# Graph attention, feed-forward layers, top-16 attention and multi-head attention

A Trainium2 kernel in raw Bass, and a series of changes to it. Each change is traced through the code, then its result is given.

The kernel works on batch elements in pairs, one per slot, with a set of SBUF buffers and PSUM banks for each slot. Every engine runs its own list of stages inside one block: the tensor engine transposes and multiplies into the `work` and `acc` banks, the scalar engine evacuates banks and takes the exponentials, the vector engine does masks, leaky ReLU, top-16 selection and normalisation, GPSIMD does reciprocal square roots and affine steps, and the sync queue moves data. `Events` numbers each increment within a batch, so that `value` gives the semaphore count at which a given step is done. Stages on different engines, and dependent instructions on one engine, are ordered by waits on these counts. On the vector engine a `mark()` memset or a `hold` increment stands between some waits and the instruction they guard.

## The inputs

The reference program's inputs, by name, type and shape:

~~~text
x: float32 [16, 512, 256]
adj: int32 [16, 512, 512]
L0_gnn_w: float32 [256, 256]
L0_gnn_a1: float32 [256, 1]
L0_gnn_a2: float32 [256, 1]
L1_gnn_attn_w: float32 [3, 512]
L1_gnn_attn_b: float32 [3]
L1_gnn_W1: float32 [3, 256, 1024]
L1_gnn_b1: float32 [3, 1024]
L1_gnn_W2: float32 [3, 1024, 256]
L1_gnn_b2: float32 [3, 256]
L1_gnn_g1: float32 [3, 256]
L1_gnn_beta1: float32 [3, 256]
L1_gnn_g2: float32 [3, 256]
L1_gnn_beta2: float32 [3, 256]
L2_gnn_W: float32 [256, 256]
L2_gnn_a: float32 [512, 1]
L3_gnn_Wq: float32 [256, 256]
L3_gnn_Wk: float32 [256, 256]
L3_gnn_Wv: float32 [256, 256]
L3_gnn_Wo: float32 [256, 256]
~~~

## The kernel

This version passes the check below. Parts that the changes do not touch are left out, as marked.

~~~python
from contextlib import ExitStack
import itertools
import concourse.bass as bass
from concourse import mybir
F32 = mybir.dt.float32
BF16 = mybir.dt.bfloat16
F32R = mybir.dt.float32r
I32 = mybir.dt.int32
ALU = mybir.AluOpType
ACT = mybir.ActivationFunctionType
P = 128
MASKED = 1e30
LOWEST = -3e38
HIGHEST = 3e38
EPS = 1e-5
TOPK = 16
ALPHA = {"L0": 0.1, "L1.0": 0.2, "L1.1": 0.2, "L1.2": 0.2, "L2": 0.2}
SLOTS = 2
class Batch:
    def __init__(self, it, ahead):
        self.it, self.ahead = it, ahead
    def times(self, count, plus=0):
        return self.it * count + (self.ahead * count + plus)
    def next(self):
        return Batch(self.it, self.ahead + 1)
    def is_number(self, number):
        return isinstance(self.it, int) and self.it + self.ahead == number
class Events:
    def __init__(self, sems, events, first=0):
        self.sems, self.first, self.places, total = sems, first, {}, 0
        for key, count in events:
            self.places.setdefault(key, []).extend(range(total, total + count))
            total += count
        self.per_batch = total
    def index(self, key, n=0):
        return self.places[key][n]
    def value(self, it, key, n=0):
        return it.times(self.per_batch, self.first + self.places[key][n] + 1)
def build(nc, x, adj, w0, a01, a02, attn_w, attn_b, w1, b1, w2, b2, g1, beta1, g2, beta2,
          w2g, a2g, wq, wk, wv, wo, out):
    B, N, D = x.shape
    L, _, F = w1.shape
    NT = N // P
    DC = D // P
    FC = F // P
    FQ = FC // 4
    HN = N // 2
    HT = NT // 2
    NH = 8
    DK = D // NH
    HPC = P // DK
    DA = D + 2
    PAIRS = B // SLOTS
    L1K = [f"L1.{l}" for l in range(L)]
    GRAPH = ["L0", "L2"]
    ATT = ["L0"] + L1K + ["L2"]
    QUADS = [(m, half, i) for m in range(DC) for half in range(2) for i in range(HT)]
    NQ = len(QUADS)
    NK = HPC * NQ
    GROUPS = 2 * DC
    HALF = [
# ... lines 62 to 116 left out
    FILLERS = {("L3", "v1"): 12}
# ... lines 118 to 129 left out
    with ExitStack() as ctx:
        def sb(name, shape, dt=F32):
            return ctx.enter_context(nc.sbuf_tensor(name, shape, dt))
        def pair(name, shape, dt=F32):
            return [sb(f"{name}_{s}", shape, dt) for s in range(SLOTS)]
        def sem(name):
            return ctx.enter_context(nc.semaphore(name))
        def signal(name, events, first=0):
            return Events([sem(f"{name}_{s}") for s in range(SLOTS)], events, first)
# ... lines 139 to 162 left out
        HX = pair("HX", [P, NT, D])
        X = pair("X", [P, NT, D])
        X1 = pair("X1", [P, NT, D])
        R = pair("R", [P, NT, D])
        XT = pair("XT", [P, DC, N])
        V = pair("V", [P, NT, DA])
        T = pair("T", [P, NT, N])
        PT = pair("PT", [P, NT, N])
# ... lines 171 to 199 left out
        def weight_tile(s, t):
            return rows_of((HX[s] if t < HT else X[s])[:])[:, t % HT, :]
        work = [[ctx.enter_context(nc.psum_tensor(f"work_{s}_{i}", [P, N], F32)) for i in range(2)]
                for s in range(SLOTS)]
        acc = [[ctx.enter_context(nc.psum_tensor(f"acc_{s}_{i}", [P, HT, D], F32)) for i in range(2)]
# ... lines 205 to 207 left out
        WEIGHTS = ["L0"] + L1K + ["L2"]
        loaded = {k: sem(f"loaded_{k.replace('.', '_')}") for k in WEIGHTS}
        folded = {k: sem(f"folded_{k.replace('.', '_')}") for k in WEIGHTS}
        consts = sem("consts")
        held = {engine: sem(f"held_{engine}") for engine in ("vector", "sync", "gpsimd")}
# ... lines 213 to 225 left out
        uses += [("rden 1", 2)]
        turn = Events(None, uses)
        assert turn.per_batch % 2 == 0
        per_bank = turn.per_batch // 2
# ... lines 230 to 250 left out
        summed = signal("summed", [(k, NT) for k in ATT])
        max_done = signal("max_done", [(k, NT) for k in ATT])
        neg_row_ready = signal("neg_row_ready", [("L2", NT)])
        edge_step = signal("edge_step", [("L0", 2)])
        topk_step = signal("topk_step", [("L2", 3 * NT)])
        lrelu_done = signal("lrelu_done", [(k, NT) for k in ATT])
        row_summed = signal("row_summed", [(k, 2 * NT) for k in L1K[1:]])
        scored = signal("scored", [(k, 2) for k in L1K[1:]])
# ... lines 259 to 263 left out
        norms += [(L1K[-1] + " x", 1), ("L1", 1)] * 2 + [("L2", 2), ("L3", 2)]
        sum_ready = signal("sum_ready", norms)
        stats_ready = signal("stats_ready", norms)
        mean_ready = signal("mean_ready", norms)
        var_ready = signal("var_ready", norms)
        rstd_ready = signal("rstd_ready", norms)
        normed = signal("normed", norms)
        affines = [(k + c, 2) for k in L1K for c in (" h", " x")][:-1]
        affine_half = signal("affine_half", affines)
        affine_done = signal("affine_done", affines)
        first_normed = signal("first_normed", [("L3", 1)])
        x1_shifted = signal("x1_shifted", [("L1", 1)])
        marked = sb("marked", [P, 16], BF16)
        def hold(eng, name="vector"):
            eng.sem_inc(held[name], 1)
        class Use:
            def __init__(self, s, it, key, n=0):
                i = turn.index(key, n)
                self.bank = work[s][i % 2]
                self.filled, self.evacuated = filled[s][i % 2], evacuated[s][i % 2]
                self.turn = it.times(per_bank, i // 2 + 1)
        class HeadUse:
            def __init__(self, s, it, place, name):
                if place < 2:
                    self.bank = flat(acc[s][place])
# ... lines 289 to 297 left out
        def tiles(half):
            return range(half * HT, (half + 1) * HT)
        def half_rows(half):
            return slice(half * HT, (half + 1) * HT)
        SOURCE = {"L0": HX, "L1.0": X1, "L1.1": X, "L1.2": X, "L2": X1, "L3": X1}
        MADE_BY = {"L1.0": "L0", "L2": "L1", "L3": "L2"}
# ... lines 304 to 316 left out
        N_LOADS = {"L0": 3, "L2": 2 + 4} | {k: 2 + 5 + 4 for k in L1K}
        N_LOADS[L1K[0]] += 2 * DC
        N_CONSTS = 8
        N_FOLDED = {"L0": 2 * DC + 1, "L2": 2 * DC} | {L1K[0]: 4} | {k: 7 for k in L1K[1:]}
        block = ctx.enter_context(nc.Block())
        @block.sync
        def _(sp):
# ... lines 324 to 331 left out
            def load_x(s, it):
                sp.dma_start(HX[s][:], x[it.times(SLOTS, s)].rearrange("(t p) d -> p t d", p=P)).then_inc(x_in.sems[s], 16)
            def row(src):
                return src.rearrange("(o d) one -> o (d one)", o=1)
            for s in range(SLOTS):
                sp.sem_inc(sent.sems[s], 32)
            load_x(0, Batch(0, 0))
            load("L0", w0_sb[:, :, 0:D], w0.rearrange("(c p) n -> p c n", p=P))
            load("L0", PT2[:, 0, 0, 0:D], row(a01).broadcast_to([P, D]))
            load("L0", PT2[:, 0, 1, 0:D], row(a02).broadcast_to([P, D]))
            for l, key in enumerate(L1K):
                if l == 0:
# ... lines 344 to 373 left out
                def stage(s, it, key):
                    sp.wait_ge(normed.sems[s], normed.value(it, "L3", half))
                    hold(sp, "sync")
                    there = out[it.times(SLOTS, s)].rearrange("(t p) d -> p t d", p=P)
                    sp.dma_start(there[:, half_rows(half), :], X[s][:, half_rows(half), :]).then_inc(sent.sems[s], 16)
# ... lines 379 to 388 left out
        def _(pool):
# ... lines 390 to 408 left out
            def wait_weights(key):
                pool.wait_ge(loaded[key], 16 * N_LOADS[key])
                hold(pool, "gpsimd")
                pool.wait_ge(folded[key], N_FOLDED[key])
                hold(pool, "gpsimd")
            def rsqrt(s, it, key, half):
# ... lines 415 to 428 left out
                def stage(s, it, key):
                    rsqrt(s, it, key + " h" if key in L1K else key, half)
                return stage
            def h_affine(half):
                def stage(s, it, key):
                    if key in L1K:
                        affine(s, it, key + " h", half, R[s], g1_sb, c1_sb)
                return stage
            def after_xsum(half):
                def stage(s, it, key):
                    rsqrt(s, it, key + " x", half)
                return stage
            def after_x(half):
                def stage(s, it, key):
                    if key == L1K[-1]:
                        rsqrt(s, it, "L1", half)
                return stage
            def x_affine(half):
                def stage(s, it, key):
                    if key == L1K[-1]:
                        return
                    if key == L1K[0] and half == 0:
                        pool.wait_ge(sent.sems[s], it.times(32, 32))
                        hold(pool, "gpsimd")
                    pool.wait_ge(scored.sems[s], scored.value(it, L1K[L1K.index(key) + 1], half))
                    hold(pool, "gpsimd")
                    affine(s, it, key + " x", half, X[s], g2_sb, beta2_sb)
                    if key == L1K[0] and half == 1:
# ... lines 457 to 460 left out
            def load_next(s, it, key):
                if it.is_number(PAIRS - 1):
                    return
                pool.wait_ge(max_done.sems[s], max_done.value(it, L1K[-1], NT - 1))
                hold(pool, "gpsimd")
                load_adj(s, it.next())
            stages = {"load": load_next, "sum0": after_sum(0), "sum1": after_sum(1), "ha0": h_affine(0), "ha1": h_affine(1),
                      "xsum0": after_xsum(0), "xsum1": after_xsum(1), "xnorm0": after_x(0), "xnorm1": after_x(1), "xa0": x_affine(0), "xa1": x_affine(1),
# ... lines 469 to 475 left out
        def _(dve):
            def fold_sources(w, a, first):
                for c in range(DC):
                    for half in range(2):
                        last = dve.tensor_tensor_reduce(PT2[:, 2 + half, first + c, :], w[:, c, 0:D], a[half], 1.0, 0.0,
                                                        ALU.mult, ALU.add, w[:, c, D + half:D + half + 1])
                        last.then_inc(folded["L0" if w is w0_sb else "L2"], 1)
            def wait_weights(key):
                dve.wait_ge(loaded[key], 16 * N_LOADS[key])
                hold(dve)
                if key == "L0":
                    fold_sources(w0_sb, [PT2[:, 0, half, 0:D] for half in range(2)], 0)
                    dve.wait_ge(folded[key], 2 * DC)
                    dve.tensor_scalar(w0_sb[:, :, D], w0_sb[:, :, D], -1.0, None, ALU.mult).then_inc(folded[key], 1)
                elif key == "L2":
                    fold_sources(wg_sb, [PT2[:, 0, 2 + half, :] for half in range(2)], DC)
                else:
                    l = L1K.index(key)
                    dve.tensor_tensor(c1_sb[:, l], c1_sb[:, l], PT2[:, 1, l, 0:D], ALU.add).then_inc(folded[key], 1)
                    bias = PT2[:, 1, 3, l:l + 1].broadcast_to([P, NT])
                    if l == 0:
                        dve.tensor_scalar(aw_sb[:, :, 0], aw_sb[:, :, 0], -1.0, None, ALU.mult).then_inc(folded[key], 1)
                        dve.memset(ab_sb[:, l], 0.0).then_inc(folded[key], 1)
                        dve.wait_ge(folded[key], 3)
                        dve.tensor_scalar(ab_sb[:, l, :, 0], bias, -1.0, None, ALU.mult).then_inc(folded[key], 1)
                    else:
                        row = awr_sb[:, l - 1]
                        shifts = PT2[:, 1, 3, 2 * P - 2 * l:2 * P - 2 * l + 2]
                        dve.tensor_scalar(row[:, 0], row[:, 0], -1.0, None, ALU.mult).then_inc(folded[key], 1)
                        dve.wait_ge(folded[key], 2)
                        hold(dve)
                        for k in range(2):
                            dve.tensor_tensor_reduce(PT2[:, 2 + k, l - 1, :], row[:, k], beta2_sb[:, l - 1], 1.0, 0.0, ALU.mult, ALU.add,
                                                     shifts[:, k:k + 1]).then_inc(folded[key], 1)
                        dve.wait_ge(folded[key], 4)
                        dve.tensor_tensor(row, row, g2_sb[:, l - 1:l].broadcast_to([P, 2, D]), ALU.mult).then_inc(folded[key], 1)
                        dve.tensor_tensor(ab_sb[:, l, :, 0], shifts[:, 0:1].broadcast_to([P, NT]), bias, ALU.subtract)\
                            .then_inc(folded[key], 1)
                        dve.tensor_copy(ab_sb[:, l, :, 1], shifts[:, 1:2].broadcast_to([P, NT])).then_inc(folded[key], 1)
                    dve.wait_ge(folded[key], N_FOLDED[key])
            places = itertools.cycle(range(16))
            def mark():
                at = next(places)
                dve.memset(marked[:, at:at + 1], 0.0)
            dve.wait_ge(consts, N_CONSTS)
            for s in range(SLOTS):
                dve.memset(den[s][:], 0.0).then_inc(evacuated[s][0], 1)
                dve.memset(rden[s][:], 0.0).then_inc(evacuated[s][1], 1)
                dve.memset(edge_nan[s][:], 0.0).then_inc(acc_evacuated[0].sems[s], 1)
                dve.memset(has_edge[s][:], 0.0).then_inc(acc_evacuated[1].sems[s], 1)
            def make_masks(s, it, key):
                dve.wait_ge(adj_in.sems[s], adj_in.value(it, "L0", 15))
                dve.tensor_scalar(pos0[s][:], pos1[s][:], 0.0, MASKED, ALU.is_equal, ALU.mult).then_inc(masked.sems[s], 1)
                dve.wait_ge(masked.sems[s], masked.value(it, "L0", 0))
                dve.tensor_copy(pos1[s][:], pos0[s][:]).then_inc(masked.sems[s], 1)
                dve.wait_ge(masked.sems[s], masked.value(it, "L0", 1))
                for t in range(NT):
                    last = dve.tensor_tensor(pos1[s][:, t, t * P:(t + 1) * P], pos0[s][:, t, t * P:(t + 1) * P],
                                             no_diag[:], ALU.mult)
                last.then_inc(masked.sems[s], 1)
                dve.wait_ge(masked.sems[s], masked.value(it, "L0", 2))
            def x_transposed(half):
                def stage(s, it, key):
                    cols = slice(0, N) if half is None else slice(half * HN, (half + 1) * HN)
                    u = Use(s, it, f"xT {key}" if half is None else f"xT{half} {key}", 1)
                    dve.wait_ge(u.filled, u.turn)
                    there, here = XT[s][:, 1, cols], u.bank[:, 0:cols.stop - cols.start]
                    dve.tensor_copy(there, here).then_inc(u.evacuated, 1)
                return stage
            def scores_of_x(s, it, key):
                u = Use(s, it, f"s {key}")
                dve.wait_ge(u.filled, u.turn)
                dve.tensor_tensor(s12[s][:], u.bank[:, 0:NT * 2].rearrange("p (t k) -> p t k", k=2),
                                  ab_sb[:, L1K.index(key)], ALU.add).then_inc(u.evacuated, 1)
            def scores_of_rows(half):
                def stage(s, it, key):
                    l = L1K.index(key)
                    dve.wait_ge(normed.sems[s], normed.value(it, L1K[l - 1] + " x", half))
                    mark()
                    for t in tiles(half):
                        for k in range(2):
                            dve.tensor_tensor_reduce(T[s][:, t, k * D:(k + 1) * D], HX[s][:, t, :], awr_sb[:, l - 1, k], 1.0,
                                                     0.0, ALU.mult, ALU.add, row_sums(s)[:, t, k:k + 1])\
                                .then_inc(row_summed.sems[s], 1)
                    dve.wait_ge(row_summed.sems[s], row_summed.value(it, key, (half + 1) * 2 * HT - 1))
                    at = half_rows(half)
                    dve.tensor_tensor(s12[s][:, at, :], row_sums(s)[:, at, :], ab_sb[:, l, at, :], ALU.add)\
                        .then_inc(scored.sems[s], 1)
                return stage
            def leaky_relu(half):
                def stage(s, it, key):
                    pos = pos1 if key in L1K else pos0
                    for t in tiles(half):
                        dve.wait_ge(summed.sems[s], summed.value(it, key, t))
                        mark()
                        if key == "L2":
                            dve.tensor_tensor_reduce(T[s][:, t, :], T[s][:, t, :], pos[s][:, t, :], 1.0, LOWEST,
                                                     ALU.subtract, ALU.max, row_max[s][:, t:t + 1]).then_inc(max_done.sems[s], 1)
                        else:
                            dve.tensor_tensor_reduce(T[s][:, t, :], T[s][:, t, :], pos[s][:, t, :], 1.0, HIGHEST,
                                                     ALU.add, ALU.min, neg_row[s][:, t:t + 1]).then_inc(max_done.sems[s], 1)
                    for t in tiles(half):
                        dve.wait_ge(max_done.sems[s], max_done.value(it, key, t))
                        if key == "L2":
                            dve.tensor_scalar(neg_row[s][:, t:t + 1], row_max[s][:, t:t + 1], -1.0, None, ALU.mult)\
                                .then_inc(neg_row_ready.sems[s], 1)
                        dve.scalar_tensor_tensor(T[s][:, t, :], T[s][:, t, :], ALPHA[key], T[s][:, t, :], ALU.mult,
                                                 ALU.max if key == "L2" else ALU.min).then_inc(lrelu_done.sems[s], 1)
                        if key == "L2":
                            dve.wait_ge(neg_row_ready.sems[s], neg_row_ready.value(it, key, t))
                            mark()
                        dve.scalar_tensor_tensor(neg_max[s][:, t:t + 1], neg_row[s][:, t:t + 1], ALPHA[key],
                                                 neg_row[s][:, t:t + 1], ALU.mult, ALU.min).then_inc(neg_max_ready.sems[s], 1)
                    if key == "L0" and half == 1:
                        edges(s, it)
                return stage
            def edges(s, it):
                dve.tensor_scalar(has_edge[s][:], neg_row[s][:], 0.5 * MASKED, None, ALU.is_lt)\
                    .then_inc(edge_step.sems[s], 1)
                dve.wait_ge(edge_step.sems[s], edge_step.value(it, "L0", 0))
                dve.reciprocal(edge_nan[s][:], has_edge[s][:]).then_inc(edge_step.sems[s], 1)
                dve.wait_ge(edge_step.sems[s], edge_step.value(it, "L0", 1))
                dve.tensor_tensor(edge_nan[s][:], edge_nan[s][:], has_edge[s][:], ALU.mult)
            def topk(t):
                def stage(s, it, key):
                    left = XT[s][:, t % DC, :]
                    dve.wait_ge(lrelu_done.sems[s], lrelu_done.value(it, key, t))
                    mark()
                    dve.max(top[s][:, t, 0:8], T[s][:, t, :]).then_inc(topk_step.sems[s], 1)
                    dve.wait_ge(topk_step.sems[s], topk_step.value(it, "L2", 3 * t))
                    mark()
                    dve.match_replace(left, top[s][:, t, 0:8], T[s][:, t, :], LOWEST).then_inc(topk_step.sems[s], 1)
                    dve.wait_ge(topk_step.sems[s], topk_step.value(it, "L2", 3 * t + 1))
                    mark()
                    dve.max(top[s][:, t, 8:16], left).then_inc(topk_step.sems[s], 1)
                return stage
            def keep(t):
                def stage(s, it, key):
                    dve.wait_ge(topk_step.sems[s], topk_step.value(it, "L2", 3 * t + 2))
                    mark()
                    dve.wait_ge(exp_done.sems[s], exp_done.value(it, key, t))
                    dve.scalar_tensor_tensor(T[s][:, t, :], T[s][:, t, :], top[s][:, t, TOPK - 1:TOPK],
                                             weight_tile(s, t), ALU.is_ge, ALU.mult).then_inc(kept.sems[s], 1)
                return stage
            def weights_transposed(t):
                def stage(s, it, key):
                    if t % HT == HT - 1:
                        half = t // HT
                        at = half_rows(half)
                        dve.wait_ge(exp_done.sems[s], exp_done.value(it, key, t))
                        dve.reciprocal(rden[s][:, at], den[s][:, at]).then_inc(rden_ready.sems[s], 1)
                    if t % 2:
                        u = Use(s, it, f"pT {key}", t)
                        dve.wait_ge(u.filled, u.turn)
                        dve.tensor_copy(PT[s][:, :, t * P:(t + 1) * P], u.bank[:].rearrange("p (j n) -> p j n", j=NT))\
                            .then_inc(u.evacuated, 1)
                return stage
            def statistics(s, it, key, half):
                dve.wait_ge(sum_ready.sems[s], sum_ready.value(it, key, half))
                for t in tiles(half):
                    last = dve.bn_stats(stats[s][:, t, :], R[s][:, t, :])
                last.then_inc(stats_ready.sems[s], 1)
                dve.wait_ge(stats_ready.sems[s], stats_ready.value(it, key, half))
                mark()
                for t in tiles(half):
                    last = dve.bn_aggr(mean_var[s][:, t, :], stats[s][:, t, :])
                last.then_inc(mean_ready.sems[s], 1)
                dve.wait_ge(mean_ready.sems[s], mean_ready.value(it, key, half))
                at = half_rows(half)
                dve.tensor_scalar(var_eps[s][:, at], mean_var[s][:, at, 1], EPS, None, ALU.add).then_inc(var_ready.sems[s], 1)
            def normalize(s, it, key, half, dst):
                dve.wait_ge(rstd_ready.sems[s], rstd_ready.value(it, key, half))
                for t in tiles(half):
                    last = dve.tensor_scalar(dst[:, t, :], R[s][:, t, :], mean_var[s][:, t, 0:1], rstd[s][:, t:t + 1],
                                             ALU.subtract, ALU.mult)
                last.then_inc(normed.sems[s], 1)
            def aggregated(half):
                def stage(s, it, key):
                    at = half_rows(half)
                    if key in L1K:
                        if key in L1K[1:]:
# ... lines 657 to 659 left out
                        for t in tiles(half):
                            last = dve.scalar_tensor_tensor(R[s][:, t, :], acc[s][half][:, t % HT, :], rden[s][:, t:t + 1],
                                                            SOURCE[key][s][:, t, :], ALU.mult, ALU.add)
                        last.then_inc(sum_ready.sems[s], 1)
                        statistics(s, it, key + " h", half)
                        dve.sem_inc(acc_evacuated[half].sems[s], 1)
                    else:
                        dve.wait_ge(acc_evacuated[half].sems[s], acc_evacuated[half].value(it, key))
                        dve.scalar_tensor_tensor(R[s][:, at, :], T[s][:, at, 0:D], 1.0, R[s][:, at, :], ALU.min, ALU.add)\
                            .then_inc(elu_done.sems[s], 1)
                        dve.wait_ge(elu_done.sems[s], elu_done.value(it, key, half))
                        dve.scalar_tensor_tensor(R[s][:, at, :], R[s][:, at, :], -1.0, SOURCE[key][s][:, at, :], ALU.add, ALU.add)\
                            .then_inc(sum_ready.sems[s], 1)
                        statistics(s, it, key, half)
                return stage
            def norm(half):
                def stage(s, it, key):
                    if key in L1K:
                        normalize(s, it, key + " h", half, HX[s])
                    else:
                        normalize(s, it, key, half, X[s] if key == "L3" else X1[s])
                return stage
            def h_transposed(half):
                def stage(s, it, key):
                    l = L1K.index(key)
                    u = Use(s, it, f"hT{half} {key}", 1)
                    dve.wait_ge(u.filled, u.turn)
                    dve.tensor_scalar(XT[s][:, 1, half * HN:(half + 1) * HN], u.bank[:, 0:HN], g1t_sb[:, l, 1:2],
                                      beta1t_sb[:, l, 1:2], ALU.mult, ALU.add).then_inc(u.evacuated, 1)
                return stage
            def after_ffn(half):
                def stage(s, it, key):
                    at = half_rows(half)
                    dve.wait_ge(affine_done.sems[s], affine_done.value(it, key + " h", half))
                    dve.wait_ge(acc_filled[half].sems[s], acc_filled[half].value(it, key + " ffn"))
                    dve.tensor_tensor(R[s][:, at, :], acc[s][half][:], R[s][:, at, :], ALU.add).then_inc(sum_ready.sems[s], 1)
                    statistics(s, it, key + " x", half)
                    dve.sem_inc(acc_evacuated[half].sems[s], 1)
                return stage
            def x_norm(half):
                def stage(s, it, key):
# ... lines 701 to 704 left out
                    for t in tiles(half):
                        last = dve.scalar_tensor_tensor(HX[s][:, t, :], R[s][:, t, :], mean_var[s][:, t, 0:1],
                                                        g2_sb[:, L - 1, :], ALU.subtract, ALU.mult)
                    last.then_inc(normed.sems[s], 1)
                    dve.wait_ge(x1_shifted.sems[s], x1_shifted.value(it, "L1"))
                    dve.wait_ge(normed.sems[s], normed.value(it, key + " x", half))
                    for t in tiles(half):
                        last = dve.scalar_tensor_tensor(R[s][:, t, :], HX[s][:, t, :], rstd[s][:, t:t + 1],
                                                        X1[s][:, t, :], ALU.mult, ALU.add)
                    last.then_inc(sum_ready.sems[s], 1)
                    statistics(s, it, "L1", half)
                return stage
            def keys(m):
                def stage(s, it, key):
                    u = Use(s, it, "k L3", m)
                    dve.wait_ge(u.filled, u.turn)
                    dve.tensor_copy(k_sb[s][:, m, :], u.bank[:]).then_inc(u.evacuated, 1)
                return stage
            def head_scores(q, part):
                m, half, i = QUADS[q]
                def stage(s, it, key):
                    for r in range(2 * part, 2 * part + 2):
                        n = HPC * q + r
                        use = HeadUse(s, it, r, f"scores {q}")
                        dve.wait_ge(use.filled, use.filled_at)
                        mark()
                        dve.tensor_tensor_reduce(score_tile(s, n), use.bank, pos0[s][:, half * HT + i, :], 1.0, HIGHEST,
                                                 ALU.add, ALU.min, head_min[s][:, n:n + 1]).then_inc(use.evacuated, 1)
                return stage
            def head_transposed(n):
                q, r = n // HPC, n % HPC
                m, half, i = QUADS[q]
                def stage(s, it, key):
                    use = HeadUse(s, it, place_of(q, r), f"pT {q}")
                    dve.wait_ge(use.filled, use.filled_at)
                    dve.tensor_copy(PT2[:, r, :, i * P:(i + 1) * P], use.bank.rearrange("p (j n) -> p j n", j=NT))\
                        .then_inc(use.evacuated, 1)
                return stage
            def heads_reciprocal(m):
                def stage(s, it, key):
                    dve.wait_ge(exp_done.sems[s], exp_done.value(it, "heads", (m + 1) * NK // DC - 1))
                    dve.reciprocal(rden3[s][:, m], den3[s][:, m]).then_inc(rden_ready.sems[s], 1)
                return stage
            def heads_normed(s, it, key):
# ... lines 749 to 751 left out
                dve.wait_ge(outputs.evacuated, outputs.done)
                dve.tensor_tensor(XT[s][:, 1, 0:HN], XT[s][:, 1, 0:HN], last.bank[:, 0:HN], ALU.mult)\
                    .then_inc(first_normed.sems[s], 1)
                use = HeadUse(s, it, 0, "rden 0")
                dve.wait_ge(use.filled, use.filled_at)
                dve.tensor_tensor(XT[s][:, 0, :], XT[s][:, 0, :], use.bank, ALU.mult).then_inc(use.evacuated, 1)
            def last_normed(s, it, key):
                use = HeadUse(s, it, 1, f"outputs {GROUPS - 1}")
# ... lines 760 to 762 left out
                dve.scalar_tensor_tensor(XT[s][:, 1, HN:N], use.bank[:, 0:HN], 0.0, chunks(R[s][:])[:, 1, HN:N],
                                         ALU.max, ALU.mult).then_inc(use.evacuated, 1)
            def after_proj(half):
                def stage(s, it, key):
                    dve.wait_ge(acc_filled[half].sems[s], acc_filled[half].value(it, "L3"))
                    for t in tiles(half):
                        last = dve.scalar_tensor_tensor(R[s][:, t, :], X1[s][:, t, :], edge_nan[s][:, t:t + 1],
                                                        acc[s][half][:, t % HT, :], ALU.mult, ALU.add)
                    last.then_inc(sum_ready.sems[s], 1)
                    statistics(s, it, "L3", half)
                    dve.sem_inc(acc_evacuated[half].sems[s], 1)
                return stage
            stages = {"masks": make_masks, "xT": x_transposed(None), "xT0": x_transposed(0), "xT1": x_transposed(1),
                      "s": scores_of_x, "sx0": scores_of_rows(0), "sx1": scores_of_rows(1), "mx0": leaky_relu(0), "mx1": leaky_relu(1),
                      "sum0": aggregated(0), "sum1": aggregated(1), "norm0": norm(0), "norm1": norm(1),
# ... lines 778 to 792 left out
        def _(act):
            def wait_weights(key):
                act.wait_ge(loaded[key], 16 * N_LOADS[key])
                act.wait_ge(folded[key], N_FOLDED[key])
            def x_transposed(half):
                def stage(s, it, key):
                    cols = slice(0, N) if half is None else slice(half * HN, (half + 1) * HN)
                    u = Use(s, it, f"xT {key}" if half is None else f"xT{half} {key}", 0)
                    act.wait_ge(u.filled, u.turn)
                    there, here = XT[s][:, 0, cols], u.bank[:, 0:cols.stop - cols.start]
                    act.activation(there, here, ACT.Copy).then_inc(u.evacuated, 1)
                return stage
            def projected(half):
                def stage(s, it, key):
                    for t in tiles(half):
                        u = Use(s, it, "v L0", t) if key == "L0" else Use(s, it, f"v{half} {key}", t % HT)
                        act.wait_ge(u.filled, u.turn)
                        w = D if key == "L3" else DA
                        act.activation(V[s][:, t, 0:w], u.bank[:, 0:w], ACT.Copy).then_inc(u.evacuated, 1)
                return stage
            def sums(half):
                def stage(s, it, key):
                    u = Use(s, it, f"bc {key}")
                    act.wait_ge(u.filled, u.turn)
                    for t in tiles(half):
                        last = act.activation(T[s][:, t, :], u.bank[:], ACT.Identity, bias=target_score(s, key, t),
                                              scale=1.0 if key == "L2" else -1.0)
                        last.then_inc(summed.sems[s], 1)
                    if half == 1:
                        act.wait_ge(summed.sems[s], summed.value(it, key, NT - 1))
                        act.sem_inc(u.evacuated, 1)
                return stage
            def exp(half):
                def stage(s, it, key):
                    for t in tiles(half):
                        to = weight_tile(s, t) if key == "L2" else T[s][:, t, :]
                        act.wait_ge(lrelu_done.sems[s], lrelu_done.value(it, key, t))
                        act.wait_ge(neg_max_ready.sems[s], neg_max_ready.value(it, key, t))
                        act.activation(to, T[s][:, t, :], ACT.Exp, bias=neg_max[s][:, t:t + 1], scale=1.0 if key == "L2" else -1.0,
                                       accum_out=den[s][:, t:t + 1]).then_inc(exp_done.sems[s], 1)
                return stage
            def weights_transposed(t):
                def stage(s, it, key):
                    u = Use(s, it, f"pT {key}", t)
                    act.wait_ge(u.filled, u.turn)
                    act.activation(PT[s][:, :, t * P:(t + 1) * P], u.bank[:].rearrange("p (j n) -> p j n", j=NT), ACT.Copy)\
                        .then_inc(u.evacuated, 1)
                return stage
            def elu_parts(half):
                def stage(s, it, key):
                    if key in L1K:
                        return
                    act.wait_ge(rden_ready.sems[s], rden_ready.value(it, key, half))
                    act.wait_ge(acc_filled[half].sems[s], acc_filled[half].value(it, key))
                    for t in tiles(half):
                        act.activation(R[s][:, t, :], acc[s][half][:, t % HT, :], ACT.Relu, scale=rden[s][:, t:t + 1])
                    for t in tiles(half):
                        last = act.activation(T[s][:, t, 0:D], acc[s][half][:, t % HT, :], ACT.Exp, scale=rden[s][:, t:t + 1])
                    last.then_inc(acc_evacuated[half].sems[s], 1)
                return stage
            def h_transposed(half):
                def stage(s, it, key):
                    l = L1K.index(key)
                    u = Use(s, it, f"hT{half} {key}", 0)
                    act.wait_ge(u.filled, u.turn)
                    act.activation(XT[s][:, 0, half * HN:(half + 1) * HN], u.bank[:, 0:HN], ACT.Identity,
                                   scale=g1t_sb[:, l, 0:1], bias=beta1t_sb[:, l, 0:1]).then_inc(u.evacuated, 1)
                return stage
            def gelu(half, quarter):
                def stage(s, it, key):
                    l = L1K.index(key)
                    for f in range(quarter * FQ, (quarter + 1) * FQ):
                        u = Use(s, it, f"g{half} {key}", f)
                        act.wait_ge(u.filled, u.turn)
                        act.activation(gT[s][:, f, :], u.bank[:, 0:HN], ACT.Gelu, bias=b1_sb[:, l, f:f + 1]).then_inc(u.evacuated, 1)
                return stage
            def queries(m):
                def stage(s, it, key):
                    u = Use(s, it, "q L3", m)
                    act.wait_ge(u.filled, u.turn)
                    act.activation(q_sb[s][:, m, :], u.bank[:], ACT.Copy, scale=-float(DK) ** -0.5).then_inc(u.evacuated, 1)
# ... lines 874 to 877 left out
                def stage(s, it, key):
                    use = HeadUse(s, it, r, f"scores {q}")
                    act.wait_ge(use.evacuated, use.done)
                    z = score_tile(s, n)
                    act.activation(z, z, ACT.Exp, bias=head_min[s][:, n:n + 1], scale=-1.0,
                                   accum_out=den3[s][:, m, half * HT + i, r:r + 1]).then_inc(exp_done.sems[s], 1)
# ... lines 884 to 887 left out
                def stage(s, it, key):
                    use = HeadUse(s, it, place_of(q, r), f"pT {q}")
                    act.wait_ge(use.filled, use.filled_at)
                    act.activation(PT2[:, r, :, i * P:(i + 1) * P], use.bank.rearrange("p (j n) -> p j n", j=NT), ACT.Copy)\
                        .then_inc(use.evacuated, 1)
# ... lines 893 to 895 left out
                def stage(s, it, key):
                    use = HeadUse(s, it, 0, f"outputs {g}")
                    act.wait_ge(use.filled, use.filled_at)
                    act.activation(XT[s][:, m, half * HN:(half + 1) * HN], use.bank[:, 0:HN], ACT.Relu).then_inc(use.evacuated, 1)
                return stage
            def rden_transposed(m):
                def stage(s, it, key):
                    use = HeadUse(s, it, 1, "rdenT 0") if m == 0 else HeadUse(s, it, 2, "rden 1")
                    act.wait_ge(use.filled, use.filled_at)
                    act.activation(T[s][0:HPC, m, :], use.bank[0:HPC, :], ACT.Copy).then_inc(use.evacuated, 1)
# ... lines 906 to 926 left out
        def _(pe):
            pe.wait_ge(consts, N_CONSTS)
            def wait_weights(key):
                pe.wait_ge(loaded[key], 16 * N_LOADS[key])
                pe.wait_ge(folded[key], N_FOLDED[key])
            def fill_in(bank, stage, key):
                for _ in range(FILLERS.get((key, stage), 0)):
# ... lines 934 to 947 left out
                def stage(s, it, key):
                    if key == "L0":
                        pe.wait_ge(x_in.sems[s], x_in.value(it, "L0", 15))
                        transpose_tiles(s, it, "xT L0", HX[s], range(NT))
                    else:
                        fill_in_ahead(s, it, f"xT{half} {key}", f"xT{half}", key)
                        pe.wait_ge(normed.sems[s], normed.value(it, MADE_BY[key], half))
                        transpose_tiles(s, it, f"xT{half} {key}", X1[s], tiles(half))
# ... lines 956 to 1030 left out
                def stage(s, it, key):
                    fill_in_ahead(s, it, f"hT{half} {key}", f"hT{half}", key)
                    pe.wait_ge(normed.sems[s], normed.value(it, key + " h", half))
                    transpose_tiles(s, it, f"hT{half} {key}", HX[s], tiles(half))
# ... lines 1035 to 1096 left out
                def stage(s, it, key):
                    use = HeadUse(s, it, place_of(q, r), f"pT {q}")
                    pe.wait_ge(exp_done.sems[s], exp_done.value(it, "heads", n))
                    pe.wait_ge(use.evacuated, use.free)
                    for j in range(NT):
                        last = pe.transpose(use.bank[:, j * P:(j + 1) * P], score_tile(s, n)[:, j * P:(j + 1) * P], ident[:])
                    last.then_inc(use.filled, 1)
# ... lines 1104 to 1122 left out
                def stage(s, it, key):
                    use = HeadUse(s, it, 1, "rdenT 0") if m == 0 else HeadUse(s, it, 2, "rden 1")
                    pe.wait_ge(rden_ready.sems[s], rden_ready.value(it, f"m{m}"))
                    pe.wait_ge(use.evacuated, use.free)
                    for t in range(NT):
                        last = pe.transpose(use.bank[0:HPC, t * P:(t + 1) * P], rden3[s][:, m, t, :], ident[:])
                    last.then_inc(use.filled, 1)
                return stage
            def rden_broadcast(m):
                def stage(s, it, key):
                    rows = HeadUse(s, it, 1, "rdenT 0") if m == 0 else HeadUse(s, it, 2, "rden 1")
                    pe.wait_ge(rows.evacuated, rows.done)
                    use = HeadUse(s, it, 0, "rden 0") if m == 0 else HeadUse(s, it, 3, "rden 1")
                    pe.wait_ge(use.evacuated, use.free)
                    pe.matmul(use.bank, head_rows[:], T[s][0:HPC, m, :], start=True, stop=True).then_inc(use.filled, 1)
                return stage
            def proj(half):
                def stage(s, it, key):
                    pe.wait_ge(acc_evacuated[half].sems[s], acc_evacuated[half].value(it, "L3") - 1)
                    for t in tiles(half):
                        for c in range(DC):
                            last = pe.matmul(acc[s][half][:, t % HT, :], XT[s][:, c, t * P:(t + 1) * P], wo_sb[:, c, :],
                                             start=(c == 0 and t % HT == 0), stop=(c == DC - 1), skip_group_check=True)
                    last.then_inc(acc_filled[half].sems[s], 1)
# ... lines 1147 to 1163 left out
_INS = ["x", "adj", "L0_gnn_w", "L0_gnn_a1", "L0_gnn_a2", "L1_gnn_attn_w", "L1_gnn_attn_b", "L1_gnn_W1",
        "L1_gnn_b1", "L1_gnn_W2", "L1_gnn_b2", "L1_gnn_g1", "L1_gnn_beta1", "L1_gnn_g2", "L1_gnn_beta2",
        "L2_gnn_W", "L2_gnn_a", "L3_gnn_Wq", "L3_gnn_Wk", "L3_gnn_Wv", "L3_gnn_Wo"]
def kernel(**inputs):
# ... lines 1168 to 1172 left out
    for name in _INS:
        a = np.ascontiguousarray(inputs[name])
        arrays[f"in_{name}"] = a
        args.append(nc.dram_tensor(f"in_{name}", a.shape, mybir.dt.from_np(a.dtype), kind="ExternalInput").ap())
    out = nc.dram_tensor("out", arrays["in_x"].shape, F32, kind="ExternalOutput").ap()
# ... lines 1178 to 1181 left out
~~~

## The check

Each version is built for the chip and then run in the instruction-level simulator with its race detector on. The run must end, and the outputs must be finite and agree with the reference within bounds. A version can fail by a data race (a PSUM bank conflict among them), a semaphore race, a deadlock, NaN or inf, wrong values, a read of memory that it has not written, or a refusal by the build. The simulator fills memory that was never written with NaN and refuses most reads of bytes that still belong to an earlier tile.

## Change 1, to the kernel above

~~~diff
--- before.py
+++ after.py
@@ -1,5 +1,4 @@
 from contextlib import ExitStack
-import itertools
 import concourse.bass as bass
 from concourse import mybir
 F32 = mybir.dt.float32
@@ -273,7 +272,7 @@
         affine_done = signal("affine_done", affines)
         first_normed = signal("first_normed", [("L3", 1)])
         x1_shifted = signal("x1_shifted", [("L1", 1)])
-        marked = sb("marked", [P, 16], BF16)
+        marked = sb("marked", [P, 1])
         def hold(eng, name="vector"):
             eng.sem_inc(held[name], 1)
         class Use:
@@ -513,10 +512,8 @@
                             .then_inc(folded[key], 1)
                         dve.tensor_copy(ab_sb[:, l, :, 1], shifts[:, 1:2].broadcast_to([P, NT])).then_inc(folded[key], 1)
                     dve.wait_ge(folded[key], N_FOLDED[key])
-            places = itertools.cycle(range(16))
             def mark():
-                at = next(places)
-                dve.memset(marked[:, at:at + 1], 0.0)
+                dve.memset(marked[:], 0.0)
             dve.wait_ge(consts, N_CONSTS)
             for s in range(SLOTS):
                 dve.memset(den[s][:], 0.0).then_inc(evacuated[s][0], 1)
~~~

The change makes `marked` a single float32 column and has every `mark()` call memset that whole column, in place of cycling through sixteen bfloat16 columns. Two things are to be checked: whether successive memsets of the same bytes of `marked` on the vector engine are ordered with no semaphore between them, and whether nothing else depends on the former shape of `marked` or on `itertools`.

In the first loop of `leaky_relu` each trip issues `dve.wait_ge(summed.sems[s], summed.value(it, key, t))`, then `mark()`, then a `tensor_tensor_reduce` that raises `max_done`. `mark()` is now `dve.memset(marked[:], 0.0)`: it writes the same 4 bytes of every partition on each call and has no `then_inc`. `summed` is raised by the scalar engine in `sums`, once per tile, so a count of 2 says that two activations ended and nothing about the memset of t = 0. Within `leaky_relu`, `max_done` is waited on only in the second loop.

The memset of t = 1 therefore follows that of t = 0 with no wait that covers it. The Trainium skill's VectorE page calls the drain between vector instructions a start-to-start gap and not a visibility fence, so issue order does not replace the wait. Two writes to one address are unordered.

At the second place, `[P, 1]` suits `marked[:]`, and the import leaves together with its `itertools.cycle(range(16))` line. Both memsets write 0.0, so a chip would keep the same bytes; the check's rule is still broken by a data race.

Verdict: it fails with a data race.

Result: the version failed with a data race.

~~~text
RaceCondition: Single-core race (core 0)
WRITE(marked) without proper synchronization with prior op WRITE(marked) which is DVE instruction #25, but this WRITE is only synchronized with DVE instructions through #24.
Prior Instruction I-903 : DVE Memset wait:S[summed_0]>=1 out=[dt.float32@marked_set:[[1, 128], [1, 1]]] mode=Const constant=0 
Current Instruction I-906 : DVE Memset wait:S[summed_0]>=2 out=[dt.float32@marked_set:[[1, 128], [1, 1]]] mode=Const constant=0 
~~~

## Change 2, to the kernel above

~~~diff
--- before.py
+++ after.py
@@ -1,5 +1,4 @@
 from contextlib import ExitStack
-import itertools
 import concourse.bass as bass
 from concourse import mybir
 F32 = mybir.dt.float32
@@ -513,10 +512,6 @@
                             .then_inc(folded[key], 1)
                         dve.tensor_copy(ab_sb[:, l, :, 1], shifts[:, 1:2].broadcast_to([P, NT])).then_inc(folded[key], 1)
                     dve.wait_ge(folded[key], N_FOLDED[key])
-            places = itertools.cycle(range(16))
-            def mark():
-                at = next(places)
-                dve.memset(marked[:, at:at + 1], 0.0)
             dve.wait_ge(consts, N_CONSTS)
             for s in range(SLOTS):
                 dve.memset(den[s][:], 0.0).then_inc(evacuated[s][0], 1)
@@ -551,7 +546,7 @@
                 def stage(s, it, key):
                     l = L1K.index(key)
                     dve.wait_ge(normed.sems[s], normed.value(it, L1K[l - 1] + " x", half))
-                    mark()
+                    hold(dve)
                     for t in tiles(half):
                         for k in range(2):
                             dve.tensor_tensor_reduce(T[s][:, t, k * D:(k + 1) * D], HX[s][:, t, :], awr_sb[:, l - 1, k], 1.0,
@@ -567,7 +562,7 @@
                     pos = pos1 if key in L1K else pos0
                     for t in tiles(half):
                         dve.wait_ge(summed.sems[s], summed.value(it, key, t))
-                        mark()
+                        hold(dve)
                         if key == "L2":
                             dve.tensor_tensor_reduce(T[s][:, t, :], T[s][:, t, :], pos[s][:, t, :], 1.0, LOWEST,
                                                      ALU.subtract, ALU.max, row_max[s][:, t:t + 1]).then_inc(max_done.sems[s], 1)
@@ -583,7 +578,7 @@
                                                  ALU.max if key == "L2" else ALU.min).then_inc(lrelu_done.sems[s], 1)
                         if key == "L2":
                             dve.wait_ge(neg_row_ready.sems[s], neg_row_ready.value(it, key, t))
-                            mark()
+                            hold(dve)
                         dve.scalar_tensor_tensor(neg_max[s][:, t:t + 1], neg_row[s][:, t:t + 1], ALPHA[key],
                                                  neg_row[s][:, t:t + 1], ALU.mult, ALU.min).then_inc(neg_max_ready.sems[s], 1)
                     if key == "L0" and half == 1:
@@ -600,19 +595,19 @@
                 def stage(s, it, key):
                     left = XT[s][:, t % DC, :]
                     dve.wait_ge(lrelu_done.sems[s], lrelu_done.value(it, key, t))
-                    mark()
+                    hold(dve)
                     dve.max(top[s][:, t, 0:8], T[s][:, t, :]).then_inc(topk_step.sems[s], 1)
                     dve.wait_ge(topk_step.sems[s], topk_step.value(it, "L2", 3 * t))
-                    mark()
+                    hold(dve)
                     dve.match_replace(left, top[s][:, t, 0:8], T[s][:, t, :], LOWEST).then_inc(topk_step.sems[s], 1)
                     dve.wait_ge(topk_step.sems[s], topk_step.value(it, "L2", 3 * t + 1))
-                    mark()
+                    hold(dve)
                     dve.max(top[s][:, t, 8:16], left).then_inc(topk_step.sems[s], 1)
                 return stage
             def keep(t):
                 def stage(s, it, key):
                     dve.wait_ge(topk_step.sems[s], topk_step.value(it, "L2", 3 * t + 2))
-                    mark()
+                    hold(dve)
                     dve.wait_ge(exp_done.sems[s], exp_done.value(it, key, t))
                     dve.scalar_tensor_tensor(T[s][:, t, :], T[s][:, t, :], top[s][:, t, TOPK - 1:TOPK],
                                              weight_tile(s, t), ALU.is_ge, ALU.mult).then_inc(kept.sems[s], 1)
@@ -636,7 +631,7 @@
                     last = dve.bn_stats(stats[s][:, t, :], R[s][:, t, :])
                 last.then_inc(stats_ready.sems[s], 1)
                 dve.wait_ge(stats_ready.sems[s], stats_ready.value(it, key, half))
-                mark()
+                hold(dve)
                 for t in tiles(half):
                     last = dve.bn_aggr(mean_var[s][:, t, :], stats[s][:, t, :])
                 last.then_inc(mean_ready.sems[s], 1)
@@ -727,7 +722,7 @@
                         n = HPC * q + r
                         use = HeadUse(s, it, r, f"scores {q}")
                         dve.wait_ge(use.filled, use.filled_at)
-                        mark()
+                        hold(dve)
                         dve.tensor_tensor_reduce(score_tile(s, n), use.bank, pos0[s][:, half * HT + i, :], 1.0, HIGHEST,
                                                  ALU.add, ALU.min, head_min[s][:, n:n + 1]).then_inc(use.evacuated, 1)
                 return stage
~~~

The change deletes `mark()` and puts `hold(dve)`, an increment of `held["vector"]`, at each place where a memset of `marked` stood. Two things are to be checked: whether each vector instruction after a `hold(dve)` still starts only once the wait before it is met, and whether `held["vector"]` can take these further increments in every batch without a semaphore race or an overflow.

All nine sites keep their `dve.wait_ge` line, and `hold` is `eng.sem_inc(held[name], 1)` on the same engine. In `topk`, `dve.max` raises `topk_step`, the wait for event `3 * t` follows, then `hold(dve)`, then `match_replace`, which reads `top`. The Trainium skill's PSUM page says that an increment attached to an engine instruction fires on its completion and that semaphore operations run on the sequencer. The vector sequencer passes the wait before it reaches the increment and `match_replace`, and by then `top` is written; `wait_weights` already guards its reduces in this form, with `dve.wait_ge(folded[key], 2)` and `hold(dve)`. In `keep`, the increment separates the `topk_step` and `exp_done` waits, and both still precede the read. The memsets had no `then_inc`, so `topk_step` still receives 3 per tile and no threshold moves.

`held` has one semaphore per engine: `hold(sp, "sync")` and `hold(pool, "gpsimd")` name theirs, and `hold(dve)` takes the default. In the printed lines the vector engine alone raises `held["vector"]`, already once per key in `wait_weights` and once more per later L1 layer. Now `topk` adds `3 * NT` per batch and slot, and `head_scores` adds `NK`. In the printed lines `held` stands only where it is made and where `hold` raises it: no wait reads it, so the count gates no instruction and its size decides no order.

Verdict: it passes the check.

Result: the version passed the check.

## Change 3, to the kernel above

~~~diff
--- before.py
+++ after.py
@@ -494,15 +494,17 @@
                     dve.tensor_tensor(c1_sb[:, l], c1_sb[:, l], PT2[:, 1, l, 0:D], ALU.add).then_inc(folded[key], 1)
                     bias = PT2[:, 1, 3, l:l + 1].broadcast_to([P, NT])
                     if l == 0:
-                        dve.tensor_scalar(aw_sb[:, :, 0], aw_sb[:, :, 0], -1.0, None, ALU.mult).then_inc(folded[key], 1)
+                        dve.tensor_scalar(aw_sb[:, :, 1], aw_sb[:, :, 1], ALPHA[key], None, ALU.mult).then_inc(folded[key], 1)
+                        dve.tensor_scalar(aw_sb[:, :, 0], aw_sb[:, :, 0], 1.0 - ALPHA[key], None, ALU.mult).then_inc(folded[key], 1)
                         dve.memset(ab_sb[:, l], 0.0).then_inc(folded[key], 1)
-                        dve.wait_ge(folded[key], 3)
-                        dve.tensor_scalar(ab_sb[:, l, :, 0], bias, -1.0, None, ALU.mult).then_inc(folded[key], 1)
+                        dve.wait_ge(folded[key], 4)
+                        dve.tensor_scalar(ab_sb[:, l, :, 0], bias, 1.0 - ALPHA[key], None, ALU.mult).then_inc(folded[key], 1)
                     else:
                         row = awr_sb[:, l - 1]
                         shifts = PT2[:, 1, 3, 2 * P - 2 * l:2 * P - 2 * l + 2]
-                        dve.tensor_scalar(row[:, 0], row[:, 0], -1.0, None, ALU.mult).then_inc(folded[key], 1)
-                        dve.wait_ge(folded[key], 2)
+                        dve.tensor_scalar(row[:, 1], row[:, 1], ALPHA[key], None, ALU.mult).then_inc(folded[key], 1)
+                        dve.tensor_scalar(row[:, 0], row[:, 0], 1.0 - ALPHA[key], None, ALU.mult).then_inc(folded[key], 1)
+                        dve.wait_ge(folded[key], 3)
                         hold(dve)
                         for k in range(2):
                             dve.tensor_tensor_reduce(PT2[:, 2 + k, l - 1, :], row[:, k], beta2_sb[:, l - 1], 1.0, 0.0, ALU.mult, ALU.add,
~~~

The change scales the two halves of the L1 attention weights, and the first layer's bias, by `ALPHA[key]` and `1.0 - ALPHA[key]` in place of a negation, with one more `folded` increment per L1 key. Two things are to be checked: whether every wait on `folded`, including those for `N_FOLDED`, covers the writes it guards, and whether `sums`, `leaky_relu` and `exp` give the reference's attention from these scores.

For `L1.1`, `folded` counts as follows: the `c1_sb` add makes 1, the scaling of `row[:, 1]` makes 2, that of `row[:, 0]` makes 3, the reduce with k = 0 makes 4 and the one with k = 1 makes 5. The line after the reduces is unchanged: `dve.wait_ge(folded[key], 4)`. It is met when the k = 0 reduce ends. The k = 1 reduce, which reads `row[:, 1]`, is not covered, and the next `dve.tensor_tensor(row, row,` overwrites both rows of `awr_sb[:, l - 1]`. That write is unordered with the read.

`N_FOLDED` falls short too: 5 increments against 4 for `L1.0`, 8 against 7 for the later layers. In `L1.0` this leaves out the bias column of `ab_sb`, whose reader `scores_of_x` first waits on `u.filled`. In `L1.1` it leaves out the last `tensor_copy` into `ab_sb`, which comes after the row rewrite.

At the second place, `sums` still scales the bank by -1.0 and `leaky_relu` still takes `ALU.min`, while the two terms now carry 0.8 and 0.2 and column 0 is not negated. The values are wrong as well, but they are compared only after the run; the data race comes first.

Verdict: it fails with a data race.

Result: the version failed with a data race.

~~~text
RaceCondition: Single-core race (core 0)
WRITE(awr_sb) without proper synchronization with prior op READ(awr_sb) which is DVE instruction #140, but this WRITE is only synchronized with DVE instructions through #139.
Prior Instruction I-1080 : DVE TENSOR_TENSOR_REDUCE out=[dt.float32@PT2_set+3072:[[4096, 128], [1, 256]], dt.float32@PT2_set+2047:[[4096, 128], [1, 1]]] in=[dt.float32@awr_sb_set+256:[[1024, 128], [1, 256]], dt.float32@beta2_sb_set:[[768, 128], [1, 256]], 0, 1] isa_opcode=174 verify=True op_name=TENSOR_TENSOR_REDUCE rd1_en=True subdim=0 shape=CustomDveShape.TTSS imm2=0.0 row=1 perf_max=0 stateful=False 
[cut]
~~~
